# A change to a kernel

A Trainium2 kernel in Tile for eight cores. Each change is traced through the code before it is run; then its result is given, and at the end why.

## The inputs

From the reference program:

~~~python
kernel_name = 'mk_flamingo_gated_d1_seqx_r4_f5d297'
~~~

The reference program's inputs, by name, type and shape, before any split over the cores:

~~~text
x: bfloat16 [4, 512, 512]
ctx_512: bfloat16 [4, 512, 128]
g_xattn: bfloat16 [1]
g_ffn: bfloat16 [1]
L0_xattn_W: bfloat16 [1, 256]
L0_xattn_b: bfloat16 [1]
L0_ffn_w1: bfloat16 [1408, 512]
L0_ffn_w2: bfloat16 [1408, 512]
L0_ffn_w3: bfloat16 [512, 1408]
~~~

## The kernel

This version passes the check below.

~~~python
from concourse import bass, mybir
from concourse.replica_groups import get_cc_xor_peer_info
ACT = mybir.ActivationFunctionType
OP = mybir.AluOpType
AX = mybir.AxisListType
BF = mybir.dt.bfloat16
F32 = mybir.dt.float32
F16 = mybir.dt.float16
I16 = mybir.dt.int16
P = 128
D = 512
H = 1408
NJ = 11
NW = 1408 * 512
MAGIC = 1536.0
def input_shard_spec():
    return {
        "x": (("core_a", "core_b"), "hbm", None),
        "ctx_512": (("core_a", "core_b"), None, None),
        "L0_ffn_w1": (("core_a", "core_b", "hbm"), None),
        "L0_ffn_w2": (("core_a", "core_b", "hbm"), None),
        "L0_ffn_w3": (("core_a", "core_b", "hbm"), None),
    }
def kernel(tc, ins, outs):
    nc = tc.nc
    V, S, G, T, SP = nc.vector, nc.scalar, nc.gpsimd, nc.tensor, nc.sync
    out = outs[0]
    out_rows = out.rearrange("b s d -> (b s) d")
    groups = [list(range(8))]
    cgroups = [(0, 4), (4, 8), (8, 11)]
    from contextlib import ExitStack
    with ExitStack() as es:
        sb = es.enter_context(tc.sbuf_pool(name="sb", bufs=1))
        ps = es.enter_context(tc.psum_pool(name="ps", bufs=1))
        def st(shape, dt, name):
            return sb.tile(shape, dt, name=name)
        def dep(frm, to):
            tc.add_manual_dep(
                frm.ins, to.ins.name,
                mybir.DependencyInfo(mybir.DependencyClass.Sync, mybir.DependencyReason.DATA), reason="order",
            )
        xb = st([P, 2, D], BF, "xb")
        xv = ins["x"][0].rearrange("(t p) d -> p t d", p=P)
        ctxn = st([P, 4, P], BF, "ctxn")
        wn = [st([88, 2, D], BF, f"wn{i}") for i in range(2)]
        w3n = st([64, H], BF, "w3n")
        gsb = st([P, 3], BF, "gsb")
        wcol = st([P, 2], BF, "wcol")
        def bc1(nm):
            return ins[nm].rearrange("(a o) -> a o", a=1).partition_broadcast(P)
        for i in range(2):
            SP.dma_start(out=wn[i][:], in_=ins[f"L0_ffn_w{i + 1}"].rearrange("(a p) d -> p a d", p=88))
        SP.dma_start(out=w3n[:], in_=ins["L0_ffn_w3"][:, :])
        SP.dma_start(out=ctxn[:], in_=ins["ctx_512"][0].rearrange("(p q) c -> p q c", q=4))
        SP.dma_start(out=wcol[:], in_=ins["L0_xattn_W"][0].rearrange("(c p) -> p c", p=P))
        SP.dma_start(out=xb[:, 0, :], in_=xv[:, 0, :])
        SP.dma_start(out=xb[:, 1, :], in_=xv[:, 1, :])
        E_ = mybir.EngineType
        es.enter_context(tc.manual_schedule(engines={E_.PE, E_.DVE, E_.Activation, E_.Pool}))
        onesb = st([P, 512], BF, "onesb")
        V.memset(onesb[:], 1.0)
        idb = st([P, P], BF, "idb")
        G.affine_select(idb[:], onesb[:, 0:P], pattern=[[1, P]], compare_op=OP.is_equal, fill=0.0, base=0, channel_multiplier=-1)
        G.dma_start(out=gsb[:, 1:2], in_=bc1("g_xattn"))
        G.dma_start(out=gsb[:, 0:1], in_=bc1("L0_xattn_b"))
        G.dma_start(out=gsb[:, 2:3], in_=bc1("g_ffn"))
        warm = st([P, 2], F32, "warm")
        S.activation(warm[:, 0:1], onesb[:, 0:1], ACT.Silu)
        ones = st([P, P], F32, "ones")
        V.memset(ones[:], 1.0 / NW)
        nhalf = st([P, 1], F32, "nhalf")
        V.memset(nhalf[:], -0.5)
        nmag = st([P, 1], F32, "nmag")
        V.memset(nmag[:], -MAGIC)
        mag = st([P, 1], F32, "mag")
        V.memset(mag[:], MAGIC)
        idh = st([P, P], F16, "idh")
        wsum = st([P, 6], F32, "wsum")
        V.memset(wsum[:], 0.0)
        part = st([P, 6], F32, "part")
        sm = ps.tile([P, 512], F32, name="sm", tag="sm")
        def warmup(n):
            for i in range(n):
                T.matmul(sm[:, 64:512], onesb[:, 0:P], onesb[:, 0:448], start=True, stop=True)
        every = st([P, 8, 6], F32, "every")
        w1all = [st([P, 8, 4, n], BF, f"w1all{a}") for a, n in enumerate((64, 112))]
        w2all = [st([P, 8, 4, n], BF, f"w2all{a}") for a, n in enumerate((64, 112))]
        w3all = st([P, 8, NJ, 64], BF, "w3all")
        recv = [st([P, 7, n], BF, f"recv{i}") for i, n in enumerate((256, 256, 256, 256))]
        cc = es.enter_context(
            tc.collective(
                replica_groups=groups,
                shared_outs=[every[:], w1all[0][:], w1all[1][:], w2all[0][:], w2all[1][:], w3all[:]] + [r[:] for r in recv],
                sems=10,
            )
        )
        pidG = G.partition_id()
        hm = st([P, 2], F32, "hm")
        G.memset(hm[:], 0.0)
        G.memset(hm[:, bass.ds(pidG % 2, 1)], 1.0)
        c = st([P, 2, D], F32, "c")
        xq = st([P, 2, D], F16, "xq")
        xT = st([P, 2, 4, P], BF, "xT")
        stt = st([P, 2, 6], F32, "stt")
        sx = st([P, 2], F32, "sx")
        nmean = st([P, 1], F32, "nmean")
        mv = st([P, 2, 2], F32, "mv")
        rr = st([P, 2], F32, "rr")
        rr2_ = st([P, 2], F32, "rr2")
        xc = st([P, 2, D], F32, "xc")
        sc_ = st([P, 2, D], F32, "sc_")
        mx = st([P, 2], F32, "mx")
        isx = st([P, 2], F32, "isx")
        ss = st([P, 2], F32, "ss")
        nk = st([P, 2], F32, "nk")
        nm4 = st([P, 2], F32, "nm4")
        nmt = st([P, 2], F32, "nmt")
        junk = st([P, D], F32, "junk")
        s12 = st([P, 2, 2], F32, "s12")
        fl2 = st([P, 2], F32, "fl2")
        kk = st([P, 2], F32, "kk")
        wm = st([P, 3], F32, "wm")
        ws = st([P, 3], F32, "ws")
        tg = st([P, 2], F32, "tg")
        k3 = st([P, 1], F32, "k3")
        k4 = st([P, 1], F32, "k4")
        k3d = st([P, 1], F32, "k3d")
        th = st([P, 2, D], F32, "th")
        thm = st([P, 2], F32, "thm")
        c1k = st([P, 2, D], F32, "c1k")
        wq = [[st([P, 4, n], BF, f"wq{i}{a}") for a, n in enumerate((64, 112))] for i in range(2)]
        w3q = st([P, NJ * 64], BF, "w3q")
        wi = es.enter_context(tc.sbuf_pool(name="wi", bufs=4))
        def c1_(t):
            return slice(t, t + 1)
        def bn(t):
            V.bn_stats(stt[:, t, :], xb[:, t, :])
        def aggr(t):
            c1 = c1_(t)
            V.bn_aggr(mv[:, t, :], stt[:, t, :])
        def aggr2(t):
            c1 = c1_(t)
            if t == 0:
                V.tensor_scalar(rr[:, c1], mv[:, t, 1:2], 1e-5, None, op0=OP.add)
            else:
                G.tensor_scalar(rr[:, c1], sx[:, 1:2], 1.0 / D, 1e-5, op0=OP.mult, op1=OP.add)
            G.tensor_tensor(rr[:, c1], rr[:, c1], nhalf[:], op=OP.pow)
        def sum1():
            S.activation(junk[:], xb[:, 1, :], ACT.Copy, accum_out=sx[:, 0:1])
            G.tensor_scalar(nmean[:], sx[:, 0:1], -1.0 / D, 0.0, op0=OP.mult, op1=OP.add)
            G.tensor_scalar(mv[:, 1, 0:1], sx[:, 0:1], 1.0 / D, 0.0, op0=OP.mult, op1=OP.add)
        def sq1():
            S.activation(junk[:], xb[:, 1, :], ACT.Square, bias=nmean[:], accum_out=sx[:, 1:2])
        def rr2(t):
            c1 = c1_(t)
            (V, G)[t].tensor_scalar(rr2_[:, c1], rr[:, c1], k4[:], 1.0, op0=OP.mult, op1=OP.add)
        def nm4_(t):
            (V, G)[t].tensor_scalar(nm4[:, c1_(t)], mv[:, t, 0:1], k4[:], -1.0, op0=OP.mult, op1=OP.mult)
        def nmt_(t):
            (V, G)[t].tensor_scalar(nmt[:, c1_(t)], thm[:, c1_(t)], k3d[:], mv[:, t, 0:1], op0=OP.mult, op1=OP.subtract)
        def tanh(t):
            S.activation(th[:, t, :], psj[:], ACT.Tanh, bias=sib[:, t : t + 1], scale=0.5, accum_out=thm[:, t : t + 1])
        def shift(t):
            c1 = c1_(t)
            (V, G)[t].tensor_scalar(nk[:, c1], rr[:, c1], nm4[:, c1], nmt[:, c1], op0=OP.mult, op1=OP.add)
        def xcenter(t, a=0, b=D):
            S.activation(xc[:, t, a:b], xb[:, t, a:b], ACT.Identity, scale=rr2_[:, t : t + 1], bias=nk[:, t : t + 1])
        def cadd(t, a=0, b=D):
            V.scalar_tensor_tensor(c[:, t, a:b], th[:, t, a:b], k3[:], xc[:, t, a:b], op0=OP.mult, op1=OP.add)
        def csq(t):
            S.activation(junk[:], c[:, t, :], ACT.Square, accum_out=ss[:, c1_(t)])
        def cmax(t):
            V.tensor_reduce(mx[:, c1_(t)], c[:, t, :], axis=AX.X, op=OP.max, apply_absolute_value=True)
        def xinv(t):
            c1 = c1_(t)
            V.tensor_scalar(mx[:, c1], mx[:, c1], 3.1622777e-11, 1.0 / 127.0, op0=OP.max, op1=OP.mult)
        def xinv2(t):
            c1 = c1_(t)
            V.reciprocal(isx[:, c1], mx[:, c1])
        def xquant(t, a=0, b=D):
            V.tensor_scalar(xq[:, t, a:b], c[:, t, a:b], isx[:, c1_(t)], MAGIC, op0=OP.mult, op1=OP.add)
        def xtrans(t, k0=0, k1=4):
            tp = ps.tile([P, 1024], F16, name="b", tag="b", bufs=7)
            for k in range(k0, k1):
                T.transpose(tp[:, (k - k0) * P : (k - k0 + 1) * P], xq[:, t, k * P : (k + 1) * P], idh[:])
            return tp
        def xevac(t, tp, k0=0, k1=4):
            dst = xT[:, t, k0:k1].rearrange("p k m -> p (k m)")
            V.tensor_scalar(dst, tp[:, 0 : (k1 - k0) * P], MAGIC, None, op0=OP.subtract)
        def xrms(t):
            c1 = c1_(t)
            V.tensor_scalar(ss[:, c1], ss[:, c1], (1.0 + 1e-6) / D, 1e-11, op0=OP.mult, op1=OP.add)
            G.tensor_tensor(ss[:, c1], ss[:, c1], nhalf[:], op=OP.pow)
        def xscales(t):
            c1 = c1_(t)
            V.tensor_scalar(s12[:, t, :], wm[:, 0:2], ss[:, c1], mx[:, c1], op0=OP.mult, op1=OP.mult)
        def xtail():
            for t in range(2):
                V.reciprocal(fl2[:, c1_(t)], s12[:, t, 1:2])
            for t in range(2):
                V.tensor_scalar(amx[:, t, 2:3], fl2[:, c1_(t)], 1e-8, None, op0=OP.mult)
            for t in range(2):
                V.tensor_scalar(kk[:, c1_(t)], nmt[:, c1_(t)], -1.0, k3[:], op0=OP.mult, op1=OP.add)
            for t in range(2):
                V.tensor_scalar(s22[:, c1_(t)], s12[:, t, 1:2], s12[:, t, 1:2], 1.0 / H, op0=OP.mult, op1=OP.mult)
            for t in range(2):
                V.tensor_scalar(ypre[:, c1_(t)], s12[:, t, 1:2], wm[:, 2:3], tg[:, 1:2], op0=OP.mult, op1=OP.mult)
            for t in range(2):
                G.tensor_scalar(c1k[:, t, :], c[:, t, :], kk[:, c1_(t)], 1.0, op0=OP.add, op1=OP.mult)
        gate = st([P, 2, H], F32, "gate")
        av = st([P, 2, H], F32, "av")
        amx = st([P, 2, 5], F32, "amx")
        asq = st([P, 2, 3], F32, "asq")
        junk2 = st([P, 512], F32, "junk2")
        pcs = [(0, 0, 8, 0, 64), (1, 0, 4, 64, 176), (1, 4, 8, 64, 176), (1, 4, 6, 64, 176), (1, 6, 8, 64, 176)]
        def uview(tile_, t, g):
            a, r0, r1, i0, i1 = pcs[g]
            return tile_[:, t, :].rearrange("p (r i) -> p r i", i=176)[:, r0:r1, i0:i1]
        def piece_mm(t, wall, g):
            a, r0, r1, i0, i1 = pcs[g]
            n = (r1 - r0) * (i1 - i0)
            pu = ps.tile([P, 512], F32, name="b", tag="b", bufs=7)
            pv = pu[:, 0:n].rearrange("p (r i) -> p r i", r=r1 - r0)
            for k in range(4):
                T.matmul(pv, xT[:, t, k, :], wall[a][:, r0:r1, k, :], start=(k == 0), stop=(k == 3))
            return pv
        def gmm(t, g):
            pv = piece_mm(t, w1all, g)
            S.activation(uview(gate, t, g), pv, ACT.Silu, scale=s12[:, t, 0:1])
        def umm(t, g, pv=None):
            pv = piece_mm(t, w2all, g) if pv is None else pv
            V.tensor_tensor(uview(av, t, g), pv, uview(gate, t, g), op=OP.mult)
        def umax(t, g):
            m = (0, 1, 3, 3, 4)[g]
            V.tensor_reduce(amx[:, t, m : m + 1], uview(av, t, g), axis=AX.XY, op=OP.max, apply_absolute_value=True)
        def usq(t, g):
            a, r0, r1, i0, i1 = pcs[g]
            jv = junk2[:, 0 : (r1 - r0) * (i1 - i0)].rearrange("p (r i) -> p r i", r=r1 - r0)
            S.activation(jv, uview(av, t, g), ACT.Square, accum_out=asq[:, t, g : g + 1])
        am = st([P, 2], F32, "am")
        ypre = st([P, 2], F32, "ypre")
        s3 = {}
        ia = st([P, 2], F32, "ia")
        sa = st([P, 2], F32, "sa")
        yy = st([P, 2], F32, "yy")
        aq = st([P, 2, H], F16, "aq")
        aT = st([P, 2, NJ, P], BF, "aT")
        ob = st([P, 2, D], BF, "ob")
        s22 = st([P, 2], F32, "s22")
        def mpre(t):
            V.tensor_reduce(am[:, c1_(t)], amx[:, t, 0 : 3 + t], axis=AX.X, op=OP.max)
        def mscale(t):
            c1 = c1_(t)
            V.tensor_scalar(am[:, c1], amx[:, t, 3 + t : 4 + t], am[:, c1], 1.0 / 127.0, op0=OP.max, op1=OP.mult)
            V.reciprocal(ia[:, c1], am[:, c1])
        def bquant(a, b, eng):
            mquant(1, (a, b), eng)
        def mquant(t, gi, eng):
            a, b = gi if isinstance(gi, tuple) else cgroups[gi]
            sl = slice(a * P, b * P)
            if eng is S:
                S.activation(aq[:, t, sl], av[:, t, sl], ACT.Identity, scale=ia[:, c1_(t)], bias=mag[:])
            else:
                eng.tensor_scalar(aq[:, t, sl], av[:, t, sl], ia[:, c1_(t)], MAGIC, op0=OP.mult, op1=OP.add)
        def mtr(t, gi):
            a, b = cgroups[gi]
            tp = ps.tile([P, 1024], F16, name="b", tag="b", bufs=7)
            for j in range(a, b):
                T.transpose(tp[:, (j - a) * P : (j - a + 1) * P], aq[:, t, j * P : (j + 1) * P], idh[:])
            return tp
        def mevac(t, gi, tp, eng):
            a, b = cgroups[gi]
            n = (b - a) * P
            dst = aT[:, t, a:b].rearrange("p j m -> p (j m)")
            if eng is V:
                V.tensor_scalar(dst, tp[:, 0:n], MAGIC, None, op0=OP.subtract)
            else:
                S.activation(dst, tp[:, 0:n], ACT.Identity, bias=nmag[:])
        def mout(t):
            c1 = c1_(t)
            V.tensor_reduce(sa[:, c1], asq[:, t, :], axis=AX.X, op=OP.add)
            V.tensor_scalar(sa[:, c1], sa[:, c1], s22[:, c1], 1e-6, op0=OP.mult, op1=OP.add)
            G.tensor_tensor(sa[:, c1], sa[:, c1], nhalf[:], op=OP.pow)
        def myy(t):
            c1 = c1_(t)
            V.tensor_scalar(yy[:, c1], am[:, c1], ypre[:, c1], sa[:, c1], op0=OP.mult, op1=OP.mult)
        rsplit = {None: (0, 8), 0: (0, 4), 1: (4, 8)}
        def stage3mm(t, gi, h=None):
            rs = slice(*rsplit[h])
            if gi == 0:
                s3[t, h] = ps.tile([P, 512], F32, name="b", tag="b", bufs=7)
            w = 64 * (rs.stop - rs.start)
            a, b = cgroups[gi]
            for j in range(a, b):
                T.matmul(
                    s3[t, h][:, 0:w].rearrange("p (r d) -> p r d", d=64), aT[:, t, j, :], w3all[:, rs, j, :],
                    start=(j == 0), stop=(j == NJ - 1),
                )
        def fin(t, h=None):
            cs = slice(64 * rsplit[h][0], 64 * rsplit[h][1])
            V.scalar_tensor_tensor(
                ob[:, t, cs], s3[t, h][:, 0 : cs.stop - cs.start], yy[:, c1_(t)], c1k[:, t, cs], op0=OP.mult, op1=OP.add
            )
        def gather(i, t, c0, c1):
            rv = recv[i]
            S.dma_start(out=out_rows[t * P : (t + 1) * P, c0:c1], in_=ob[:, t, c0:c1])
            for arm in tc.SwitchCoreId([mybir.EngineType.Pool, mybir.EngineType.SP], n=256):
                me = arm.logical % 8
                if me != 0:
                    peer = get_cc_xor_peer_info(arm.logical, me, node_id_4=arm.node_id_4)
                    cc.remote_dma(
                        rv[:, me - 1, :], ob[:, t, c0:c1], remote_sem=cc.sems[6 + i],
                        pid=peer.peer_pid, routing_id=peer.peer_routing_id, dma_engine_mask=peer.peer_dma_mask,
                    )
                else:
                    cc.wait_entry_barrier(synchronizes=[])
                    total = 0
                    for r in range(1, 8):
                        back = get_cc_xor_peer_info(arm.logical + r, r, node_id_4=arm.node_id_4)
                        total += bin(back.peer_dma_mask).count("1")
                    cc.wait_inc(cc.sems[6 + i], total, acquire=[rv[:]])
                    dst = out_rows.rearrange("(r h p) d -> p r h d", r=8, h=2)
                    SP.dma_start(out=dst[:, 1:8, t, c0:c1], in_=rv[:])
        def tile_tp(dt=BF):
            return ps.tile([P, 1024], dt, name="b", tag="b", bufs=7)
        def w12_tr(i):
            tp = tile_tp()
            for a in range(2):
                for k in range(4):
                    o = k * 176 + a * 88
                    T.transpose(tp[:, o : o + 88], wn[i][:, a, k * P : (k + 1) * P], idb[0:88, 0:88])
            return tp
        wps = [None, None]
        qa = {}
        def wq1(i, a, eng=V):
            i0, i1 = ((0, 64), (64, 176))[a]
            n = i1 - i0
            q = wi.tile([P, 1024], I16, name="q", tag="q")
            qa[i, a] = q[:, 0 : 4 * n].rearrange("p (k i) -> p k i", k=4)
            src = wps[i][:, 0:704].rearrange("p (k i) -> p k i", k=4)[:, :, i0:i1]
            if eng is V:
                V.tensor_scalar(qa[i, a], src, ws[:, i : i + 1], None, op0=OP.mult)
            else:
                S.activation(qa[i, a], src, ACT.Copy, scale=ws[:, i : i + 1])
        def wq2(i, a, eng=V):
            eng.tensor_scalar(wq[i][a][:], qa[i, a], 1.0, -1.0, op0=OP.min, op1=OP.max)
        def wsend(i, a):
            dst = (w1all, w2all)[i][a]
            sem = cc.sems[1 + 2 * i + a]
            n = cc.remote_dma_broadcast_einops(
                dst[:].rearrange("p r k i -> p r (k i)"), wq[i][a][:].rearrange("p k i -> p (k i)"), remote_sem=sem,
                repeat="R p f -> S p R f",
            )
            cc.wait_inc(sem, n, acquire=[dst[:]])
        wjunk = st([P, 1024], BF, "wjunk")
        warmup(8)
        for i in range(2):
            S.activation(wjunk[0:88, 0:512], wn[i][:, 0, :], ACT.Abs, accum_out=wsum[0:88, 2 * i : 2 * i + 1])
            V.tensor_reduce(wsum[0:88, 2 * i + 1 : 2 * i + 2], wn[i][:, 1, :], axis=AX.X, op=OP.add, apply_absolute_value=True)
        S.activation(wjunk[0:64, 0:704], w3n[:, 0:704], ACT.Abs, accum_out=wsum[0:64, 4:5])
        V.tensor_reduce(wsum[0:64, 5:6], w3n[:, 704:1408], axis=AX.X, op=OP.add, apply_absolute_value=True)
        wjb = st([P, P], BF, "wjb")
        wcm = st([P, 2], BF, "wcm")
        G.tensor_scalar(wjb[:], onesb[:, 0:P], wcol[:, 1:2], 0.0, op0=OP.mult, op1=OP.add)
        G.tensor_scalar(wcm[:], hm[:], wcol[:, 0:1], 0.0, op0=OP.mult, op1=OP.add)
        ct = tile_tp()
        for q in range(4):
            T.transpose(ct[:, q * P : (q + 1) * P], ctxn[:, q, :], idb[:])
        T.matmul(sm[:, 0:6], ones[:], wsum[:], start=True, stop=True)
        V.tensor_copy(part[:], sm[:, 0:6])
        inc = cc.remote_dma_broadcast_einops(every[:], part[:], remote_sem=cc.sems[0], repeat="R p f -> S p R f")
        cc.wait_inc(cc.sems[0], inc, acquire=[every[:]])
        ctT = st([P, 4 * P], BF, "ctT")
        S.activation(
            ctT[:].rearrange("p (m q) -> p q m", q=4), ct[:, 0 : 4 * P].rearrange("p (q m) -> p q m", q=4), ACT.Copy
        )
        S.activation(tg[:, 0:1], gsb[:, 1:2], ACT.Tanh)
        sum1()
        sib = st([P, 2], F32, "sib")
        for t in range(2):
            for h in range(2):
                T.matmul(
                    sm[:, 8 + t : 9 + t], ctT[:, (2 * h + t) * P : (2 * h + t + 1) * P], wcm[:, h : h + 1],
                    start=(h == 0), stop=(h == 1),
                )
        psj = ps.tile([P, 512], F32, name="b", tag="b", bufs=7)
        T.matmul(psj[:], wjb[:], ctT[:], start=True, stop=True)
        wps[0] = w12_tr(0)
        wps[1] = w12_tr(1)
        bn(0)
        V.tensor_scalar(sib[:], sm[:, 8:10], gsb[:, 0:1], 0.5, op0=OP.add, op1=OP.mult)
        aggr(0)
        V.tensor_scalar(k4[:], tg[:, 0:1], 0.4, None, op0=OP.mult)
        V.tensor_scalar(k3d[:], tg[:, 0:1], -0.3 / D, None, op0=OP.mult)
        aggr2(0)
        nm4_(0)
        V.tensor_scalar(k3[:], tg[:, 0:1], 0.3, None, op0=OP.mult)
        V.tensor_copy(idh[:], idb[:])
        tanh(0)
        sq1()
        V.tensor_reduce(wm[:], every[:].rearrange("p r (f e) -> p f r e", e=2), axis=AX.XY, op=OP.add)
        nmt_(0)
        rr2(0)
        V.tensor_scalar(wm[:], wm[:], 1e-5, None, op0=OP.max)
        shift(0)
        V.reciprocal(ws[:], wm[:])
        aggr2(1)
        wq1(0, 0)
        wq2(0, 0)
        wsend(0, 0)
        rr2(1)
        nm4_(1)
        xcenter(0, 0, 256)
        xcenter(0, 256, 512)
        t3 = tile_tp()
        for j in range(NJ):
            T.transpose(t3[:, j * 64 : (j + 1) * 64], w3n[:, j * P : (j + 1) * P], idb[0:64, 0:64])
        wq1(1, 0, S)
        tanh(1)
        cadd(0, 0, 256)
        cadd(0, 256, 512)
        csq(0)
        wq1(0, 1, S)
        wq2(1, 0)
        wsend(1, 0)
        nmt_(1)
        shift(1)
        cmax(0)
        xinv(0)
        xinv2(0)
        xcenter(1)
        wq1(1, 1, S)
        warmup(15)
        xquant(0, 0, 256)
        txa = xtrans(0, 0, 2)
        xquant(0, 256, 512)
        txb = xtrans(0, 2, 4)
        wq2(0, 1)
        wsend(0, 1)
        warmup(2)
        xevac(0, txa, 0, 2)
        xevac(0, txb, 2, 4)
        xrms(0)
        cadd(1)
        xscales(0)
        cmax(1)
        csq(1)
        gmm(0, 0)
        xinv(1)
        wq2(1, 1)
        wsend(1, 1)
        xinv2(1)
        xrms(1)
        w3i = wi.tile([P, 1024], I16, name="q", tag="q")
        S.activation(w3i[:, 0 : NJ * 64], t3[:, 0 : NJ * 64], ACT.Copy, scale=ws[:, 2:3])
        xquant(1)
        tx1 = xtrans(1)
        u00 = piece_mm(0, w2all, 0)
        xevac(1, tx1)
        xscales(1)
        V.tensor_scalar(w3q[:], w3i[:, 0 : NJ * 64], 1.0, -1.0, op0=OP.min, op1=OP.max)
        i3 = cc.remote_dma_broadcast_einops(
            w3all[:].rearrange("p r j d -> p r (j d)"), w3q[:], remote_sem=cc.sems[5], repeat="R p f -> S p R f"
        )
        cc.wait_inc(cc.sems[5], i3, acquire=[w3all[:]])
        umm(0, 0, u00)
        gmm(1, 0)
        umax(0, 0)
        S.activation(tg[:, 1:2], gsb[:, 2:3], ACT.Tanh)
        usq(0, 0)
        xtail()
        umm(1, 0)
        umax(1, 0)
        gmm(0, 1)
        gmm(0, 2)
        usq(1, 0)
        umm(0, 1)
        umax(0, 1)
        umm(0, 2)
        mpre(0)
        umax(0, 2)
        usq(0, 1)
        usq(0, 2)
        gmm(1, 1)
        mscale(0)
        mquant(0, 0, V)
        mquant(0, 1, S)
        mquant(0, 2, G)
        mout(0)
        gmm(1, 2)
        umm(1, 1)
        umax(1, 1)
        umm(1, 3)
        ta = [mtr(0, 0), mtr(0, 1)]
        umm(1, 4)
        ta.append(mtr(0, 2))
        for gi in range(3):
            mevac(0, gi, ta[gi], S)
        umax(1, 3)
        umax(1, 4)
        mpre(1)
        mscale(1)
        usq(1, 1)
        myy(0)
        for gi in range(3):
            stage3mm(0, gi, 0)
        bquant(0, 5, V)
        bquant(5, 8, S)
        usq(1, 2)
        bquant(8, 11, G)
        fin(0, 0)
        gather(0, 0, 0, 256)
        stage3mm(0, 0, 1)
        stage3mm(0, 1, 1)
        tb = [mtr(1, gi) for gi in range(3)]
        mevac(1, 0, tb[0], V)
        mevac(1, 1, tb[1], S)
        stage3mm(0, 2, 1)
        mevac(1, 2, tb[2], V)
        mout(1)
        fin(0, 1)
        gather(1, 0, 256, 512)
        myy(1)
        for gi in range(3):
            stage3mm(1, gi, 0)
        for gi in range(3):
            stage3mm(1, gi, 1)
        fin(1, 0)
        gather(2, 1, 0, 256)
        fin(1, 1)
        gather(3, 1, 256, 512)
~~~

## The check

Each version is built for the chip and then run in the instruction-level simulator with its race detector on. The run must end, and the outputs must be finite and agree with the reference within bounds. A version can fail by a data race, a semaphore race, a deadlock, NaN or inf, wrong values, a read of memory that it has not written, or a refusal by the build. The simulator fills memory that was never written with NaN and refuses most reads of bytes that still belong to an earlier tile. Tile gives a tile its slot at its first write; tiles of one tag take their slots in the order in which the code first writes them, while other ready work may be reordered; a deadlock over slots is found when the kernel is built. The race detector takes semaphore waits and drains, with what follows from them, as order. Queue order serves between TensorE's matmuls and transposes, except in the row-tile case below; on another engine it does not order a compute instruction's write after an earlier compute instruction's read, whatever the distance. It also counts as data races, when nothing orders them, two engines on one PSUM bank and 32-partition quadrant, reads included; two matmuls from different row tiles of one tiling mode into one bank and quadrant; and two Pool instructions in which different Q7 cores both read or both write the same 16 partitions, the cores being counted from each operand's start partition. A wait on an engine's compute instruction covers its earlier compute instructions. Most reads of SBUF or PSUM bytes last written under another tensor's name are refused, padding included.

## Change 1, to the kernel above

~~~diff
--- before.py
+++ after.py
@@ -184,8 +184,11 @@
             for k in range(k0, k1):
                 T.transpose(tp[:, (k - k0) * P : (k - k0 + 1) * P], xq[:, t, k * P : (k + 1) * P], idh[:])
             return tp
-        def xevac(t, tp, k0=0, k1=4):
+        def xevac(t, tp, k0=0, k1=4, eng=V):
             dst = xT[:, t, k0:k1].rearrange("p k m -> p (k m)")
+            if eng is S:
+                S.activation(dst, tp[:, 0 : (k1 - k0) * P], ACT.Identity, bias=nmag[:])
+                return
             V.tensor_scalar(dst, tp[:, 0 : (k1 - k0) * P], MAGIC, None, op0=OP.subtract)
         def xrms(t):
             c1 = c1_(t)
@@ -216,12 +219,14 @@
         def uview(tile_, t, g):
             a, r0, r1, i0, i1 = pcs[g]
             return tile_[:, t, :].rearrange("p (r i) -> p r i", i=176)[:, r0:r1, i0:i1]
-        def piece_mm(t, wall, g):
+        def piece_mm(t, wall, g, mid=None):
             a, r0, r1, i0, i1 = pcs[g]
             n = (r1 - r0) * (i1 - i0)
             pu = ps.tile([P, 512], F32, name="b", tag="b", bufs=7)
             pv = pu[:, 0:n].rearrange("p (r i) -> p r i", r=r1 - r0)
             for k in range(4):
+                if k == 3 and mid is not None:
+                    mid()
                 T.matmul(pv, xT[:, t, k, :], wall[a][:, r0:r1, k, :], start=(k == 0), stop=(k == 3))
             return pv
         def gmm(t, g):
@@ -284,7 +289,7 @@
         def myy(t):
             c1 = c1_(t)
             V.tensor_scalar(yy[:, c1], am[:, c1], ypre[:, c1], sa[:, c1], op0=OP.mult, op1=OP.mult)
-        rsplit = {None: (0, 8), 0: (0, 4), 1: (4, 8)}
+        rsplit = {None: (0, 8), 0: (0, 4), 1: (4, 8), 2: (4, 6), 3: (6, 8)}
         def stage3mm(t, gi, h=None):
             rs = slice(*rsplit[h])
             if gi == 0:
@@ -415,21 +420,20 @@
         t3 = tile_tp()
         for j in range(NJ):
             T.transpose(t3[:, j * 64 : (j + 1) * 64], w3n[:, j * P : (j + 1) * P], idb[0:64, 0:64])
+        tanh(1)
         wq1(1, 0, S)
-        tanh(1)
         cadd(0, 0, 256)
         cadd(0, 256, 512)
-        csq(0)
         wq1(0, 1, S)
-        wq2(1, 0)
-        wsend(1, 0)
         nmt_(1)
         shift(1)
         cmax(0)
+        wq2(1, 0)
+        wsend(1, 0)
         xinv(0)
         xinv2(0)
         xcenter(1)
-        wq1(1, 1, S)
+        csq(0)
         warmup(15)
         xquant(0, 0, 256)
         txa = xtrans(0, 0, 2)
@@ -439,24 +443,30 @@
         wsend(0, 1)
         warmup(2)
         xevac(0, txa, 0, 2)
-        xevac(0, txb, 2, 4)
+        xevac(0, txb, 2, 4, S)
+        wq1(1, 1, S)
+        cadd(1)
+        cmax(1)
         xrms(0)
-        cadd(1)
-        xscales(0)
-        cmax(1)
         csq(1)
         gmm(0, 0)
         xinv(1)
         wq2(1, 1)
         wsend(1, 1)
         xinv2(1)
-        xrms(1)
+        xscales(0)
         w3i = wi.tile([P, 1024], I16, name="q", tag="q")
         S.activation(w3i[:, 0 : NJ * 64], t3[:, 0 : NJ * 64], ACT.Copy, scale=ws[:, 2:3])
-        xquant(1)
-        tx1 = xtrans(1)
-        u00 = piece_mm(0, w2all, 0)
-        xevac(1, tx1)
+        txs = []
+        def tx1a():
+            xquant(1, 0, 256)
+            txs.append(xtrans(1, 0, 2))
+        u00 = piece_mm(0, w2all, 0, tx1a)
+        xquant(1, 256, 512)
+        txs.append(xtrans(1, 2, 4))
+        xrms(1)
+        xevac(1, txs[0], 0, 2)
+        xevac(1, txs[1], 2, 4)
         xscales(1)
         V.tensor_scalar(w3q[:], w3i[:, 0 : NJ * 64], 1.0, -1.0, op0=OP.min, op1=OP.max)
         i3 = cc.remote_dma_broadcast_einops(
@@ -523,9 +533,11 @@
         myy(1)
         for gi in range(3):
             stage3mm(1, gi, 0)
-        for gi in range(3):
-            stage3mm(1, gi, 1)
+        for h in (2, 3):
+            for gi in range(3):
+                stage3mm(1, gi, h)
         fin(1, 0)
         gather(2, 1, 0, 256)
-        fin(1, 1)
+        fin(1, 2)
+        fin(1, 3)
         gather(3, 1, 256, 512)
~~~

### Trace

1. Hunks in order.
 - `xevac` gains `eng=V` and an S branch: ScalarE reads a `tp` bank and writes `xT`, with bias `nmag`.
 - `piece_mm` gains `mid`, called before k == 3.
 - `rsplit` gains keys 2: (4, 6) and 3: (6, 8).
 - Hunk 4 moves `tanh(1)` ahead of `wq1(1, 0, S)`, `wq2(1, 0)`/`wsend(1, 0)` after `cmax(0)`, and `csq(0)` after `xcenter(1)`; it removes `wq1(1, 1, S)` from there.
 - Hunk 5 sends `xevac(0, txb, ...)` to S, places `wq1(1, 1, S)` after it, puts `cadd(1)`, `cmax(1)` before `xrms(0)`, moves `xscales(0)` after `xinv2(1)`, splits `xquant(1)`, `xtrans(1)` and `xevac(1)` in halves (the first half of the quantise and transposes inside the `u00` piece), and moves `xrms(1)` later. It touches tag "b", `xq`, `xT`, `ss`, `s12`.
 - The last hunk splits the final half of stage 3 into h = 2 and 3, with `fin(1, 2)` and `fin(1, 3)`. It touches `s3`, `ob`, tag "b".

2. `xevac` on S. Is the activation legal? The input `tp` is F16 in PSUM, the bias is the F32 [P, 1] tile `nmag`, and the output is BF in SBUF. The Trainium skill's PSUM page lets ScalarE read PSUM at any dtype, aligned to its element size. `V.memset(nmag[:], -MAGIC)` writes the bias early. The value is tp - 1536, as on V. `txa` and `txb` are separate tiles of tag "b", so V and S read different banks. The S half writes `xT[:, 0, 2:4]`, the V half `xT[:, 0, 0:2]`. No conflict here.

3. Hunk 4 order. `tanh(1)` reads `psj` and `sib`, both written long before, by the matmul and by `V.tensor_scalar(sib[:], ...)`. `wq2(1, 0)` reads `qa[1, 0]`, which `wq1(1, 0, S)` fills earlier. `nmt_(1)` needs `thm` column 1 from `tanh(1)`, which is earlier. `csq(0)` reads `c[:, 0, :]` from the two `cadd(0, ...)` calls, which precede it. `xcenter(1)` reads `rr2_` and `nk` column 1, set by `rr2(1)` and `shift(1)`. Every producer stands above its consumer.

4. Tag "q", bufs=4: first writes run (0,0), (1,0), (0,1), (1,1), `w3i`. The fifth takes the slot of (0,0), whose last reader `wq2(0, 0)` is far earlier. `wq1(1, 1, S)` now precedes `wq2(1, 1)`, so that pair is in order.

5. Tag "b", bufs=7: `ct`, `psj`, `wps[0]`, `wps[1]`, `t3`, `txa`, `txb` fill seven slots. The eighth, for `gmm(0, 0)`, needs one release: `ct` was freed by the `ctT` copy and `psj` by `tanh(1)`. The ninth, `u00`, takes another such slot. The tenth, inside `mid`, can have `wps[0]`, freed by `wq1(0, 1, S)`. The eleventh can have `wps[1]` or `txa`. None of these slot waits points forward in the code.

6. `mid` runs between k = 2 and k = 3 of an open accumulation. The transposes write a different tile, hence another bank, so the `first_mm` clearing, which covers one bank, leaves `u00` alone. PE waits there for `xquant(1, 0, 256)` on V, which stands earlier than any V work that needs `u00` (`umm(0, 0, u00)` comes later). No cycle on that account.

7. `xscales(0)`. Its line is `V.tensor_scalar(s12[:, t, :], wm[:, 0:2], ss[:, c1], mx[:, c1], ...)`, the only writer of `s12`; `s12 = st([P, 2, 2], F32, "s12")` has no memset. Its readers are `gmm` (`scale=s12[:, t, 0:1]`) and `xtail`. Does the first reader still come after the write? In the passing code the order was `xrms(0)`, `cadd(1)`, `xscales(0)`, `cmax(1)`, `csq(1)`, `gmm(0, 0)`. After the change it is `xrms(0)`, `csq(1)`, `gmm(0, 0)`, `xinv(1)`, `wq2(1, 1)`, `wsend(1, 1)`, `xinv2(1)`, `xscales(0)`.

8. Follow that read. `gmm(0, 0)` traces four matmuls and then `S.activation(uview(gate, t, g), pv, ACT.Silu, scale=s12[:, t, 0:1])` with t = 0. Only calls made so far have been traced; `xscales(0)` has not been called, and `xscales(1)` comes later still. `gmm` defers nothing, as no list or callback holds the activation back. Dependencies are recorded from accesses in code order, so the read of `s12[:, 0, 0:1]` has no producer to wait for. The later V write becomes a write after a read: it waits for the Silu, not the reverse. On every schedule the scale is bytes that no instruction has written under the name `s12`.

9. Could the bytes be defined by chance? `s12` is a tile of its own in a bufs=1 pool, written only by `xscales`; it gets its slot at its first write, and there is none before this read. The simulator holds NaN there at best. The read itself is therefore what fails, before the NaN could travel through `gate` to `av` and the output.

10. Remaining places. `xrms(1)` follows `csq(1)` and precedes `xscales(1)`, so `ss` column 1 is in order. `txs[0]` and `txs[1]` exist before their `xevac`. `stage3mm(1, gi, 2)` has w = 128 and `w3all[:, 4:6, j, :]`; `fin(1, 2)` writes columns 256:384 and `fin(1, 3)` 384:512, which together cover `gather(3, 1, 256, 512)`. Each h allocates at gi == 0 and ends at j = 10 with stop. All of these close.

11. Weighing. The slot, bank and engine changes hold. Moving `xscales(0)` below `gmm(0, 0)` makes the Silu read a scale that was never written, on every core and every schedule, and nothing earlier in the run is disturbed. The forecast is a failure by a read of unwritten memory; a NaN in the outputs would only be its later consequence, and a build complaint over the tile without a slot is the lesser alternative.

Verdict before the run: it reads memory that it has not written, or goes out of bounds (chance of passing: 3 in 100).

### Result

The version read memory that it had not written, or went out of bounds.

~~~text
concourse.bass_interp.WorkerFailure: Worker process crashed during simulation: 4 (exit code 1), 5 (exit code 1), 6 (exit code 1), 8 (exit code 1)
Worker 4 raised RuntimeError: Attempt to read data for sbuf tensor s12_174 (id: 51) accessed memory that's uninitialized
(The other workers' errors are in this exception's `raised`, and on stderr.)
~~~

## Trying a fix

Steps 7 to 9 found it. Worker 4's `s12_174` is the tile `s12`, whose column 0 the Silu of `gmm(0, 0)` reads before moved `xscales(0)` writes it. That call must stand after `xrms(0)` and before `gmm(0, 0)`; only its move is undone.

~~~diff
--- before.py
+++ after.py
@@ -450,4 +450,5 @@
         xrms(0)
         csq(1)
+        xscales(0)
         gmm(0, 0)
         xinv(1)
@@ -455,5 +456,4 @@
         wsend(1, 1)
         xinv2(1)
-        xscales(0)
         w3i = wi.tile([P, 1024], I16, name="q", tag="q")
         S.activation(w3i[:, 0 : NJ * 64], t3[:, 0 : NJ * 64], ACT.Copy, scale=ws[:, 2:3])
~~~

The scale of `gmm(0, 0)` now has a writer above it, whose inputs `wm`, `ss` column 0 and `mx` column 0 are all written earlier. VectorE waits only for the Pool power of `xrms(0)`, which waits for nothing later, so no cycle arises. No tile or slot is added. The remaining risk is a hidden fault in the halved transposes inside the open accumulation or in the three live stage 3 tiles; the recount finds neither. Chance of passing: 90 in 100.

The patched version passed the check.

The pass confirms that the early `xscales(0)` closes the unwritten read and that no second fault lay behind it in the simulator; the patched version was not run on a chip. The patch cures the fault. It gives up one part of the change, `xscales(0)` below `xinv2(1)`, so `xinv(1)` to `xinv2(1)` again queue behind it on VectorE. The remaining hunks passed together, and none of them was tested alone. By the code, moving `gmm(0, 0)` below the moved `xscales(0)` would also put the write before the read.

## Why change 1 failed

Tile takes dependencies from the accesses in code order, so a read traced before the first write of its bytes has no producer to wait for. Before the change, the place of `xscales(0)` above `gmm(0, 0)` was all that protected the scale of the Silu, since `s12` has no memset.

A chip would be harmed (not run): the order comes from the program, so ScalarE would scale piece 0 of `gate` by whatever bytes lay there, and the outputs would be wrong.

The trace in hindsight. The forecast was right, and by the true cause. Step 5 holds on a recount: seven tiles, then `gmm(0, 0)`, `u00` and two tiles of transposes make eleven, and the releases it names (`ct` by the `ctT` copy, `psj` by `tanh(1)`, `wps[0]` by `wq1(0, 1, S)`) agree with the code. Steps 7 and 8 decide the case and hold. Step 9's "at best" on NaN is settled: the simulator refused the read itself. The pass of the patched version fits steps 2, 5, 6 and 10 on the remaining edits.

To carry over. When a change moves a call that is the first to write some bytes of a tile, find every read of those bytes in code order, scale and bias operands inside helpers included, and check that each still has a write of them above it.
